# A change to a kernel

A Trainium2 kernel in raw Bass. Each change is traced through the code before it is run; then its result is given, and at the end why.

## The inputs

From the reference program:

~~~python
kernel_name = 'mk_decoder_postln_d1_seqx_r4_e786a2'
~~~

The reference program's inputs, by name, type and shape:

~~~text
x: float32 [16, 256, 256]
ctx_1024: float32 [16, 256, 256]
L0_attn_qkv_w: float32 [768, 256]
L0_attn_qkv_b: float32 [768]
L0_attn_proj_w: float32 [256, 256]
L0_attn_proj_b: float32 [256]
L0_xattn_Wq: float32 [256, 256]
L0_xattn_bq: float32 [256]
L0_xattn_Wk: float32 [256, 256]
L0_xattn_bk: float32 [256]
L0_xattn_Wv: float32 [256, 256]
L0_xattn_bv: float32 [256]
L0_ffn_gate_w: float32 [16, 256]
L0_ffn_w_gate_up: float32 [16, 256, 256]
L0_ffn_w_down: float32 [16, 128, 256]
L0_ffn_shared_w_gate: float32 [704, 256]
L0_ffn_shared_w_up: float32 [704, 256]
L0_ffn_shared_w_down: float32 [256, 704]
L0_ffn_shared_gate_w: float32 [1, 256]
~~~

## The kernel

This version passes the check below. Parts that the changes do not touch are left out, as marked.

~~~python
from contextlib import ExitStack
import numpy as np
import concourse.bass as bass
from concourse import mybir
P = 128
ALU = mybir.AluOpType
ACT = mybir.ActivationFunctionType
AX = mybir.AxisListType
F32 = mybir.dt.float32
F32R = mybir.dt.float32r
I32 = mybir.dt.int32
NB = 16
# ... lines 13 to 15 left out
HD = D // H
TT = N // P
KC = D // P
TILES = NB * TT
GH = 4
GROUPS = H // GH
HALF = H // 2
# ... lines 23 to 27 left out
E = 16
NR = E + 2
BLOCKS = 2 * NB * N // P + E - 1
CLEAR = -(-BLOCKS // NB)
LOG_P = P.bit_length() - 1
FF = 704
FC = -(-FF // P)
FF_PAD = FC * P
# ... lines 36 to 48 left out
class Pipeline:
    def __init__(self, first, loop0, loop1, last, users, count=NB):
        self.first, self.loop0, self.loop1, self.last, self.users, self.count = first, loop0, loop1, last, users, count
# ... lines 52 to 56 left out
        before = sum(0 <= i + u[2] < self.count for i in range(self.first, upto) for u in mine)
# ... lines 58 to 60 left out
    def steps(self, eng, body, shorter=0):
# ... lines 62 to 64 left out
        if loop1 > self.loop0:
            with eng.Fori(0, (loop1 - self.loop0) // 2) as j:
# ... lines 67 to 70 left out
def product(pe, out, lhs, rhs, chunks=KC):
    todo = [(c, l, r) for c in range(chunks) for l, r in ((0, 0), (1, 0), (0, 1))]
    for n, (c, l, r) in enumerate(todo):
        last = pe.matmul(out, lhs(l, c), rhs(r, c), start=(n == 0), stop=(n == len(todo) - 1))
# ... lines 75 to 77 left out
def self_attention(nc, a, heads_dram, stacks_dram, ident, expert_rows, w_sgu, w_sdn, low):
# ... lines 79 to 82 left out
    with ExitStack() as ctx:
        def sb(name, shape, dt=F32):
            return ctx.enter_context(nc.sbuf_tensor(name, [P] + shape, dt))
        def sem(name):
            return ctx.enter_context(nc.semaphore(name))
# ... lines 88 to 152 left out
        GU_PIECES, S_PIECES, S_FIRST = KC * 3, KC * 3 + FC // 2, 2
# ... lines 154 to 163 left out
        def spread(name, lo, hi):
            return a[name].rearrange("(o n) -> o n", o=1)[:, lo:hi].broadcast_to([P, hi - lo])
        block = ctx.enter_context(nc.Block())
        @block.sync
        def _(sp):
# ... lines 169 to 180 left out
            def parts_out(b, kind, parts, order, done):
                for slot, part in enumerate(order):
# ... lines 183 to 338 left out
        def _(act):
# ... lines 340 to 357 left out
            def step(i):
                p, s, t, x = i + 2, i, i - 1, i - 2
                if s.inside():
                    if s.n == 0:
                        act.wait_ge(rows_zero, 1)
                    act.dma_start(expert_rows.rearrange("(k p) d -> p k d", p=P)[:, s.n * CLEAR:(s.n + 1) * CLEAR, :],
                                  no_rows[:].unsqueeze(1).broadcast_to([P, CLEAR, D])).then_inc(rows_cleared, 16)
# ... lines 365 to 402 left out
        def _(dve):
            dve.wait_ge(weights_hi, KC + 1)
            for c in range(KC):
                hi = w_qkv[:, 0, c, 0:2 * D].bitcast(F32).rearrange("p (o d s) -> p o d s", d=HD, s=HALF)
                dve.tensor_tensor(w_qkv[:, 1, c, 0:2 * D].rearrange("p (o d s) -> p o d s", d=HD, s=HALF),
                                  by_dim(w_raw[:, c, 0:2 * D]), hi, ALU.subtract)
            dve.tensor_tensor(w_qkv[:, 1, :, 2 * D:3 * D], w_raw[:, :, 2 * D:3 * D], w_qkv[:, 0, :, 2 * D:3 * D].bitcast(F32),
                              ALU.subtract).then_inc(weights_lo, 1)
# ... lines 411 to 421 left out
            def table(v, tile):
                return v[:, tile].unsqueeze(2).broadcast_to([P, 2, KC, P])
            def rotate(out, src, tile):
                o, s, w, h = columns(out), columns(src), table(sin_e, tile), P // 2
                dve.tensor_tensor(o[:, :, :, 0:h], s[:, :, :, h:P], w[:, :, :, 0:h], ALU.mult)
                return dve.tensor_tensor(o[:, :, :, h:P], s[:, :, :, 0:h], w[:, :, :, h:P], ALU.mult)
            def times_cos(out, src, tile):
                return dve.tensor_tensor(columns(out), columns(src), table(cos_e, tile), ALU.mult)
            dve.wait_ge(tables_in, 5 * 16)
            for tile in range(TT):
                for wide, thin in ((cos_e, cos_t), (sin_e, sin_t)):
                    dve.tensor_copy(wide[:, tile].rearrange("p q (d s) -> p q d s", s=HALF),
                                    thin[:, tile].unsqueeze(3).broadcast_to([P, 2, HD, HALF])).then_inc(bias_step, 1)
# ... lines 435 to 437 left out
            for tile in range(TT):
# ... lines 439 to 441 left out
                dve.tensor_tensor(roped_b[:, tile], roped_b[:, tile], t2[:, 0], ALU.add).then_inc(bias_step, 1)
# ... lines 443 to 446 left out
            def lo_of(i, name, hl, hi_done, b):
                dve.wait_ge(hi_done, b.n + 1)
                bank = fetch(i, name)
                dve.tensor_tensor(hl[:, 1], bank.rearrange("p (c t) -> p c t", c=KC), hl[:, 0].bitcast(F32),
                                  ALU.subtract).then_inc(read[BANK[name]], 1)
# ... lines 452 to 457 left out
            def step(i):
                p, s, x = i + 2, i, i - 2
                for n in range(H):
                    if s.inside():
# ... lines 462 to 469 left out
                        dve.tensor_reduce(neg_m[c][:, :, row], ps_s[n % 2].rearrange("p (t k) -> p t k", t=TT),
                                          AX.X, ALU.max, negate=True).then_inc(max_done, 1)
# ... lines 472 to 475 left out
                    if n == 7 and p.inside():
# ... lines 477 to 479 left out
                        dve.tensor_tensor(v_aug[p.n % VS][:, :, :, 0:HD], bank.rearrange("p (t h d) -> p t h d", t=TT, d=HD),
                                          v_b.rearrange("p (h d) -> p h d", d=HD).unsqueeze(1).broadcast_to([P, TT, H, HD]),
                                          ALU.add).then_inc(read[BANK["V"]], 1)
# ... lines 483 to 488 left out
        def _(pool):
# ... lines 490 to 492 left out
            def step(i):
                p = i + 2
                if p.inside():
                    pool.wait_ge(x_hi, p.n + 1)
                    pool.tensor_tensor(x_hl[:, 1], xT[p.par][:], x_hl[:, 0].bitcast(F32), ALU.subtract).then_inc(x_lo, 1)
                    for tile in range(TT):
                        pool.wait_ge(read[BANK[f"QK{tile}"]], use(i, f"QK{tile}"))
                        pool.tensor_tensor(t1[:, tile], t1[:, tile], t2[:, tile], ALU.add).then_inc(rope_b, 1)
# ... lines 501 to 503 left out
                        pool.tensor_tensor(t1[:, tile], t1[:, tile], roped_b[:, tile], ALU.add).then_inc(roped, 1)
                j = i.n - S_FIRST - 1
                if 0 <= j < S_PIECES:
                    pool.wait_ge(s_hi, j + 1)
                    pool.tensor_tensor(shared_part(1, j), s_raw[j % 2][:], shared_part(0, j).bitcast(F32), ALU.subtract
                                       ).then_inc(s_lo, 1)
            pipe.steps(pool, step)
def cross_attention(nc, a, heads_dram, x2_all, x2T_hl, logits, ident):
# ... lines 512 to 515 left out
    with ExitStack() as ctx:
        def sb(name, shape, dt=F32):
            return ctx.enter_context(nc.sbuf_tensor(name, [P] + shape, dt))
        def sem(name):
            return ctx.enter_context(nc.semaphore(name))
# ... lines 521 to 542 left out
        mv = sb("mv", [2, TT, 2])
        var_e = sb("var_e", [2, TT])
        rstd = sb("rstd", [2, TT])
# ... lines 546 to 600 left out
        def spread(name):
            return a[name].rearrange("(o n) -> o n", o=1).broadcast_to([P, D])
        def one(ap, b, how):
# ... lines 604 to 606 left out
        def _(sp):
# ... lines 608 to 611 left out
            def load(b):
# ... lines 613 to 616 left out
                for t in range(TT):
                    sp.dma_start(heads[b.par][:, t], one(heads_in_dram, b, "o r d w -> r (o d) w")[t * P:(t + 1) * P, 0:HD + 1]
                                 ).then_inc(heads_in[b.par], 16)
                sp.dma_start(cT[b.par][:], cT_dram[:, :, bass.ds(b.n * N, N)]).then_inc(cT_in[b.par], 16)
                sp.dma_start(xr[b.par][:], one(x_dram, b, "o p t d -> p (o t) d")).then_inc(xr_in[b.par], 16)
# ... lines 622 to 709 left out
        def _(act):
# ... lines 711 to 722 left out
            def step(i):
# ... lines 724 to 731 left out
                if b.inside():
# ... lines 733 to 737 left out
                    for q in range(TT):
                        last = act.activation(p2[:, q, :], out[:, q * N:(q + 1) * N], ACT.Exp, bias=neg_m2[:, q:q + 1],
# ... lines 740 to 744 left out
                if s.inside():
# ... lines 746 to 749 left out
                    for e in range(KC):
                        last = act.activation(xk_f[:, e, :], out[:, e * N:(e + 1) * N], ACT.Identity, bias=xk_b[:, e:e + 1])
# ... lines 752 to 758 left out
                    for e in range(KC):
                        last = act.activation(xq_f[:, e, :], out[:, e * N:(e + 1) * N], ACT.Identity,
                                              bias=xq_b[:, e:e + 1], scale=float(D) ** -0.5)
# ... lines 762 to 769 left out
        def _(dve):
            dve.memset(minus_half[:], -0.5).then_inc(consts, 1)
            dve.wait_ge(tables_in, 4 * 16)
            dve.tensor_scalar(xq_b[:], xq_b[:], float(D) ** -0.5, None, ALU.mult).then_inc(consts, 1)
            for n, (_, dst, raw) in enumerate(staged):
                dve.wait_ge(weights_hi, n + 1)
                dve.tensor_tensor(dst[:, 1], raw, dst[:, 0].bitcast(F32), ALU.subtract).then_inc(weights_lo, 1)
# ... lines 777 to 779 left out
            def lo_of(i, name, hl, hi_done, b):
                dve.wait_ge(hi_done, b.n + 1)
                out = fetch(i, name)
                dve.tensor_tensor(hl[:, 1], out.rearrange("p (c t) -> p c t", c=KC), hl[:, 0].bitcast(F32),
                                  ALU.subtract).then_inc(read[bank[name]], 1)
            def norm_stats(which, v, b):
# ... lines 786 to 790 left out
                for q in range(TT):
                    last = dve.bn_aggr(mv[:, which, q, :], stats[:, which, q, :])
                last.then_inc(mv_done[which], 1)
            def norm_apply(which, v, b, done):
                dve.wait_ge(rstd_done[which], b.n + 1)
                dve.wait_ge(mv_done[which], b.n + 1)
                for q in range(TT):
                    dve.tensor_scalar(v[:, q, :], v[:, q, :], mv[:, which, q, 0:1], rstd[:, which, q:q + 1],
                                      ALU.subtract, ALU.mult).then_inc(done, 1)
            def heads_normed(b):
                dve.wait_ge(heads_in[b.par], 16 * TT * (b.turn + b.c // 2 + 1))
                dve.reciprocal(rec[:], heads[b.par][:, :, HD, :]).then_inc(rec_done, 1)
# ... lines 803 to 805 left out
                for t in range(TT):
                    last = dve.tensor_tensor(att[:, t].rearrange("p (d w) -> p d w", w=HD), heads[b.par][:, t, 0:HD, :],
                                             rec[:, t].unsqueeze(1).broadcast_to([P, HD, HD]), ALU.mult)
                last.then_inc(att_done, 1)
            def step(i):
# ... lines 811 to 815 left out
                if b.inside():
                    if b.least(1):
                        dve.wait_ge(read[bank["S2"]], use(i - 1, "S2"))
                    dve.tensor_reduce(neg_m2[:], fetch(i, "S2").rearrange("p (t k) -> p t k", t=TT), AX.X, ALU.max,
                                      negate=True).then_inc(max2_done, 1)
                if s.inside():
                    dve.wait_ge(xb_done, s.n + 1)
                    dve.tensor_tensor(x1[s.par][:], fetch(i, "PJ").rearrange("p (t d) -> p t d", t=TT), xb[:],
                                      ALU.add).then_inc(read[bank["PJ"]], 1)
                    dve.wait_ge(read[bank["PJ"]], use(i, "PJ"))
                    norm_stats(0, x1[s.par], s)
                if b.inside():
                    dve.wait_ge(read[bank["S2"]], use(i, "S2"))
                    dve.reciprocal(rec2[:], sum2[:]).then_inc(rec2_done, 1)
# ... lines 830 to 833 left out
                if b.inside():
# ... lines 835 to 838 left out
                    for q in range(TT):
                        last = dve.scalar_tensor_tensor(out=x2[:, q, :], in0=out[:, q * D:(q + 1) * D],
                                                        scalar=rec2[:, q:q + 1], in1=x1[b.par][:, q, :],
                                                        op0=ALU.mult, op1=ALU.add)
# ... lines 843 to 845 left out
                if s.inside():
                    lo_of(i, "X1T", x1_hl, x1_hi, s)
                    dve.tensor_tensor(xv[:], fetch(i, "XV").rearrange("p (t d) -> p t d", t=TT),
                                      xv_b[:].unsqueeze(1).broadcast_to([P, TT, D]), ALU.add).then_inc(read[bank["XV"]], 1)
# ... lines 850 to 856 left out
                if s.inside():
# ... lines 858 to 860 left out
                    dve.tensor_tensor(xq_hl[:, 1], xq_f[:], xq_hl[:, 0].bitcast(F32), ALU.subtract).then_inc(xq_lo, 1)
# ... lines 862 to 865 left out
        def _(pool):
            def norm_root(which, b):
# ... lines 868 to 871 left out
                pool.tensor_scalar(var_e[:, which], mv[:, which, :, 1], EPS, None, ALU.add).then_inc(var_done[which], 1)
                pool.wait_ge(var_done[which], b.n + 1)
                pool.tensor_tensor(rstd[:, which], var_e[:, which], minus_half[:], ALU.pow).then_inc(rstd_done[which], 1)
            def step(i):
                s, b = i, i - 1
                if s.inside():
                    pool.wait_ge(c_hi, s.n + 1)
                    pool.tensor_tensor(c_hl[:, 1], cT[s.par][:], c_hl[:, 0].bitcast(F32), ALU.subtract).then_inc(c_lo, 1)
# ... lines 880 to 882 left out
                    pool.tensor_tensor(xb[:], xr[s.par][:], pj_b[:].unsqueeze(1).broadcast_to([P, TT, D]), ALU.add).then_inc(xb_done, 1)
# ... lines 884 to 886 left out
                if s.inside():
                    pool.wait_ge(xk_hi, s.n + 1)
                    pool.tensor_tensor(xk_hl[:, 1], xk_f[:], xk_hl[:, 0].bitcast(F32), ALU.subtract).then_inc(xk_lo, 1)
            pool.wait_ge(tables_in, 4 * 16)
            pool.wait_ge(consts, 1)
            pipe.steps(pool, step)
def back_end(nc, a, logits, x2_all, x2T_hl, w_sgu, w_sdn, low, xs, ys, out, ident):
    GROUP = 512
# ... lines 895 to 905 stand in the diff
    PAIRS = TILES // 2
    with ExitStack() as ctx:
        def sb(name, shape, dt=F32):
            return ctx.enter_context(nc.sbuf_tensor(name, [P] + shape, dt))
        def sem(name):
            return ctx.enter_context(nc.semaphore(name))
        used = [0]
        def in_low(columns):
            used[0] += columns
            return low[:, used[0] - columns:used[0]]
        w_gu = sb("w_gu", [E, 2, KC, 2 * P], F32R)
        w_dn = sb("w_dn", [E, 2, D], F32R)
        pos = sb("pos", [2, TILES], I32)
        block_expert = sb("block_expert", [BLOCKS], I32)
        w_top = sb("w_top", [2, TILES])
        w_shared = in_low(TILES)
        tri = in_low(P)
        ones = in_low(P)
        falling = in_low(E)
        blocks = in_low(BLOCKS)
        top1 = in_low(TILES)
        top2 = in_low(TILES)
        first = in_low(TILES)
        count_i = sb("count_i", [E], I32)
        room = sb("room", [E])
        end = [sb(f"end{p}", [E]) for p in range(2)]
        ended = in_low(BLOCKS)
        gap = in_low(TILES)
        gap_exp = in_low(TILES)
        gate_exp = in_low(TILES)
        xg = [sb(f"xg{p}", [2, KC, GROUP], F32R) for p in range(2)]
        hid = [in_low(GROUP) for p in range(2)]
        hid_hl = [sb(f"hid_hl{p}", [2, GROUP], F32R) for p in range(2)]
        rows = [in_low(2 * D).rearrange("p (k d) -> p k d", k=2) for p in range(RING4)]
        stats = [in_low(6) for p in range(4)]
# ... lines 941 to 946 stand in the diff
        hit, rest, one1, one2, both, upto0, upto1, ranks = (
            on_down(n).rearrange("p (t e) -> p t e", e=E) for n in range(8))
        upto = [upto0, upto1]
        before = on_down(8, 3)[:, 0:BLOCKS * E].rearrange("p (b e) -> p b e", e=E)
        held = [on_down(HELD_AT + 2 * g, 2).rearrange("p (q d) -> p q d", d=D) for g in range(HELD)]
        moved = [w_gu[:, t // 2, t % 2].rearrange("p c n -> p (c n)").bitcast(F32).rearrange("p (k d) -> p k d", k=2)
                 for t in range(TILES)]
        xe = [row[:, 0, :] for row in rows]
# ... lines 955 to 961 left out
        ps_before = ps_gate[RANKS_AT % 2].rearrange("p (t e) -> p t e", e=E)
        ps_total = ps_up[RANKS_AT % 2].rearrange("p (t e) -> p t e", e=E)
# ... lines 964 to 967 left out
        routed = sem("routed")
        consts_set = sem("consts_set")
        gap_ready = sem("gap_ready")
        exps_done = sem("exps_done")
# ... lines 972 to 974 left out
        placed = sem("placed")
# ... lines 976 to 984 left out
        y_read = sem("y_read")
# ... lines 986 to 994 left out
        heT_full = sem("heT_full")
        heT_hi = sem("heT_hi")
        heT_lo = sem("heT_lo")
        ye_full = sem("ye_full")
        ye_done = sem("ye_done")
        added = sem("added")
        summed = sem("summed")
        stats_done = sem("f_stats_done")
# ... lines 1003 to 1008 stand in the diff
        xT_dram = x2T_hl.rearrange("q (c p) t -> p q c t", p=P)
        out_dram = out.rearrange("(t p) d -> p t d", p=P)
        xs_dram = xs.rearrange("(k p) d -> k p d", p=P)
        ys_dram = ys.rearrange("(k p) d -> k p d", p=P)
        gu_dram = a["w_gate_up"].rearrange("e (c p) n -> e p c n", p=P)
        dn_dram = a["w_down"].rearrange("e p n -> p e n")
        PIECES = E + E // 2
        def piece_source(n):
            return gu_dram[n] if n < E else dn_dram[:, 2 * (n - E):2 * (n - E) + 2, :]
        def piece(r, n):
            return w_gu[:, n, r] if n < E else w_dn[:, 2 * (n - E):2 * (n - E) + 2, r, :]
        def tile(t):
            return x2_all[:, t, :]
        def expert_steps(eng, body, ahead=0, before=None):
# ... lines 1023 to 1026 left out
                    before(turn, steps)
                for c in steps:
                    body(Step(turn, c, BY))
            run(0, range(start))
            with eng.Fori(0, turns) as j:
                run(j, range(start, start + BY))
            run(0, range(start + BY * turns, BLOCKS + 3 + ahead))
        SENT = 32 * TILES // RING4
        def sent(t):
# ... lines 1036 to 1041 stand in the diff
            return BY // RING4 * k.turn + k.c // RING4 + 1
        block = ctx.enter_context(nc.Block())
        @block.sync
        def _(sp):
            def load_group(g):
                if g >= 2:
                    sp.wait_ge(up_full, FC * (g - 1))
                for part in range(2):
                    sp.dma_start(xg[g % 2][:, part].bitcast(F32), xT_dram[:, part, :, g * GROUP:(g + 1) * GROUP]
                                 ).then_inc(xg_in[g % 2], 16)
            def load_raw(lo, hi):
                for n in range(lo, hi):
# ... lines 1054 to 1056 left out
            load_group(0)
            load_group(1)
            for dst, src in ((tri, a["tri"]), (falling, a["falling"]), (blocks, a["blocks"])):
                sp.dma_start(dst[:], src).then_inc(consts_in, 16)
            load_raw(0, 4)
            load_group(2)
            load_raw(4, 8)
            load_group(3)
            load_raw(8, 20)
# ... lines 1066 to 1072 stand in the diff
            def load_block(k):
                if k.least(RING4):
                    sp.wait_ge(xeT_full, k.n - RING4 + 1)
                sp.dma_start(xe[k.c % RING4][:], xs_dram[bass.ds(k.n, 1)].rearrange("o p d -> p (o d)")
                             ).then_inc(xe_in[k.c % RING4], 16)
            def step(k):
                if k.static and k.n == 0:
                    for b in range(RING4 - 1):
                        load_block(Step(0, b, BY))
                if there(k + 3):
                    load_block(k + 3)
                y = k - 4
                if there(y) and y.least(0):
                    sp.wait_ge(ye_done, y.n + 1)
# ... lines 1087 to 1092 stand in the diff
                sp.dma_start(out_dram[:, t, :], tile(t)).then_inc(out_done, 16)
            sp.wait_ge(out_done, 16 * TILES)
        @block.tensor
        def _(pe):
            def group(k):
                return 2 * k.turn + k.c // FC
            def hidden(k):
                f, buf = k.c % FC, k.c // FC % 2
                if f == 0:
                    pe.wait_ge(xg_in[buf], 32 * (k.turn + k.c // FC // 2 + 1))
                if k.least(2):
                    pe.wait_ge(silu_done, k.n - 1)
                if k.static and k.n == RANKS_AT:
# ... lines 1106 to 1112 left out
            def down(k):
                f = k.c % FC
                if f == 0 and k.least(FC):
                    pe.wait_ge(y_read, GT * group(k))
                pe.wait_ge(hid_lo, k.n + 1)
                for q in range(GT):
                    for n, (l, r) in enumerate(((0, 0), (1, 0), (0, 1))):
                        last = pe.matmul(ps_y[q][:, 0:D], hid_hl[k.c % 2][:, l, q * P:(q + 1) * P],
                                         w_sdn[:, r, f, :], start=(f == 0 and n == 0), stop=(f == FC - 1 and n == 2))
                if f == FC - 1:
                    last.then_inc(y_full, 1)
            def rank_counts():
# ... lines 1125 to 1127 left out
                pe.wait_ge(silu_done, RANKS_AT - 1)
                pe.wait_ge(hid_done, RANKS_AT - 1)
                pe.matmul(ps_before, tri[:], both, start=True, stop=True).then_inc(counted, 1)
                pe.matmul(ps_total, ones[:], both, start=True, stop=True).then_inc(counted, 1)
            def chunk(c, turn=0):
                k = Step(turn, c, 2 * FC)
                hidden(k)
                if k.least(1):
                    down(k - 1)
            for c in range(RANKS_AT):
                chunk(c)
# ... lines 1139 to 1148 stand in the diff
            pe.wait_ge(raw_lo, PIECES)
            expert = {}
            def load_experts(turn, steps):
                expert.clear()
                c0, c1 = max(steps[0] - 3, 0), min(steps[-1], BLOCKS)
                _, values = nc.values_load_multi_w_load_instructions(
                    block_expert[0:1, bass.ds(BY * turn + c0, c1 - c0)], engines=[mybir.EngineType.PE], min_val=0, max_val=E - 1,
                    skip_runtime_bounds_check_because="routing clamps the ids to 0 .. E - 1 on the chip")
# ... lines 1157 to 1190 left out
            hidden(Step(0, FIRST_LATE))
            for c in range(FIRST_LATE + 1, CHUNKS):
                chunk(c)
            down(Step(0, CHUNKS - 1))
        @block.scalar
        def _(act):
            def silu(c):
                act.wait_ge(gate_full, c + 1)
                if c >= 2:
                    act.wait_ge(hid_lo, c - 1)
                act.activation(hid[c % 2][:], ps_gate[c % 2][:, :], ACT.Silu).then_inc(silu_done, 1)
            def hi(c):
                act.wait_ge(hid_done, c + 1)
                if c >= 2:
                    act.wait_ge(up_full, c)
                act.copy(hid_hl[c % 2][:, 0], hid[c % 2][:]).then_inc(hid_hi, 1)
            def split(n):
                if n >= PIECES:
                    return
                act.wait_ge(raw_in[n % RING4], 16 * (n // RING4 + 1))
                if n == E:
                    act.wait_ge(placed, 1)
                    act.wait_ge(held_added, GT * HELD)
                act.copy(piece(0, n), rows[n % RING4][:]).then_inc(raw_hi, 1)
            def chunks(lo, hi_):
                for c in range(lo, hi_):
                    silu(c)
# ... lines 1218 to 1224 stand in the diff
                    if c >= SPLIT_AT:
                        split(2 * (c - SPLIT_AT) + 1)
            chunks(0, FIRST_LATE)
            def step(k):
                if there(k):
                    act.wait_ge(xeT_full, k.n + 1)
                    if k.least(2):
                        act.wait_ge(gu_full, k.n - 1)
# ... lines 1233 to 1235 left out
                    act.wait_ge(gu_full, b.n + 1)
                    if b.least(2):
                        act.wait_ge(heT_full, b.n - 1)
                    act.activation(he[b.c % 2][:], ps_gu[b.c % 2][:, 0:P], ACT.Silu).then_inc(he_silu, 1)
                b = k - 2
                if b.least(0) and there(b):
                    act.wait_ge(heT_full, b.n + 1)
                    if b.least(2):
# ... lines 1244 to 1250 stand in the diff
                return v[:].unsqueeze(2).broadcast_to([P, TILES, E])
            expert_logits = logits[:, :, 0:E]
            fall = falling[:].unsqueeze(1).broadcast_to([P, TILES, E])
            def best():
                dve.wait_ge(consts_in, 3 * 16)
                dve.tensor_reduce(top1[:], expert_logits, AX.X, ALU.max).then_inc(routed, 1)
                dve.wait_ge(routed, 1)
                dve.tensor_tensor(hit, expert_logits, each(top1), ALU.is_equal).then_inc(routed, 1)
                dve.wait_ge(routed, 2)
                dve.tensor_tensor(hit, hit, fall, ALU.mult).then_inc(routed, 1)
                dve.wait_ge(routed, 3)
                dve.tensor_reduce(first[:], hit, AX.X, ALU.max).then_inc(routed, 1)
                dve.wait_ge(routed, 4)
                dve.tensor_tensor(one1, fall, each(first), ALU.is_equal).then_inc(routed, 1)
            def second_best():
                dve.wait_ge(routed, 5)
                dve.scalar_tensor_tensor(out=rest, in0=one1, scalar=-3.0e38, in1=expert_logits, op0=ALU.mult,
                                         op1=ALU.add).then_inc(routed, 1)
                dve.wait_ge(routed, 6)
                dve.tensor_reduce(top2[:], rest, AX.X, ALU.max).then_inc(routed, 1)
                dve.wait_ge(routed, 7)
                dve.tensor_tensor(gap[:], top2[:], top1[:], ALU.subtract).then_inc(gap_ready, 1)
                dve.tensor_tensor(hit, rest, each(top2), ALU.is_equal).then_inc(routed, 1)
            def chosen():
                dve.wait_ge(routed, 8)
                dve.tensor_tensor(hit, hit, fall, ALU.mult).then_inc(routed, 1)
                dve.wait_ge(routed, 9)
                dve.tensor_reduce(first[:], hit, AX.X, ALU.max).then_inc(routed, 1)
                dve.wait_ge(routed, 10)
                dve.tensor_tensor(one2, fall, each(first), ALU.is_equal).then_inc(routed, 1)
                dve.wait_ge(routed, 11)
                dve.tensor_tensor(both, one1, one2, ALU.add).then_inc(both_ready, 1)
            def counts():
                dve.wait_ge(counted, 2)
# ... lines 1285 to 1310 stand in the diff
                dve.tensor_copy(count_i[:], at[:, TILES - 1]).then_inc(routed, 1)
                dve.wait_ge(routed, n + 2)
                dve.tensor_scalar(count_i[:], count_i[:], P - 1, None, ALU.add).then_inc(routed, 1)
                dve.wait_ge(routed, n + 3)
                dve.tensor_scalar(count_i[:], count_i[:], LOG_P, None, ALU.logical_shift_right).then_inc(routed, 1)
                dve.wait_ge(routed, n + 4)
# ... lines 1317 to 1323 stand in the diff
                    step, src, dst = 1 << n, end[n % 2], end[1 - n % 2]
                    dve.wait_ge(routed, ROOMS + n)
# ... lines 1326 to 1352 stand in the diff
            def hold(g):
                dve.wait_ge(y_full, g + 1)
                for q in range(GT):
                    dve.tensor_scalar(held[g][:, q, :], ps_y[q][:, 0:D], w_shared[:, GT * g + q:GT * g + q + 1], None,
                                      ALU.mult).then_inc(y_read, 1)
            def add_held(g):
                rows_sent(g)
                dve.wait_ge(y_read, GT * (g + 1))
                for q in range(GT):
                    t = GT * g + q
                    dve.tensor_tensor(tile(t), tile(t), held[g][:, q, :], ALU.add).then_inc(held_added, 1)
            def outputs(g):
                dve.wait_ge(y_full, g + 1)
                rows_sent(g)
                for q in range(GT):
                    t = GT * g + q
                    dve.scalar_tensor_tensor(out=tile(t), in0=ps_y[q][:, 0:D], scalar=w_shared[:, t:t + 1], in1=tile(t),
                                             op0=ALU.mult, op1=ALU.add).then_inc(y_read, 1)
            def lo(n):
                if n < PIECES:
                    dve.wait_ge(raw_hi, n + 1)
                    dve.tensor_tensor(piece(1, n), rows[n % RING4][:], piece(0, n).bitcast(F32), ALU.subtract).then_inc(raw_lo, 1)
            def gated(c):
                dve.wait_ge(silu_done, c + 1)
                dve.wait_ge(up_full, c + 1)
                dve.tensor_tensor(hid[c % 2][:], hid[c % 2][:], ps_up[c % 2][:, :], ALU.mult).then_inc(hid_done, 1)
# ... lines 1379 to 1384 stand in the diff
                    lo(2 * (c - SPLIT_AT))
# ... lines 1386 to 1416 stand in the diff
                    add_held(1)
            outputs(EARLY - 1)
            def step(k):
                if there(k):
                    dve.wait_ge(xeT_hi, k.n + 1)
                    dve.tensor_tensor(xeT_hl[k.c % 2][:, 1], ps_xeT[k.c % 2][:, 0:D].rearrange("p (c t) -> p c t", c=KC),
                                      xeT_hl[k.c % 2][:, 0].bitcast(F32), ALU.subtract).then_inc(xeT_lo, 1)
                b = k - 1
                if b.least(0) and there(b):
                    dve.wait_ge(he_silu, b.n + 1)
                    dve.tensor_tensor(he[b.c % 2][:], he[b.c % 2][:], ps_gu[b.c % 2][:, P:2 * P], ALU.mult).then_inc(he_done, 1)
                b = k - 2
                if b.least(0) and there(b):
                    dve.wait_ge(heT_hi, b.n + 1)
                    dve.tensor_tensor(heT_hl[b.c % 2][:, 1], ps_heT[b.c % 2][:, 0:P], heT_hl[b.c % 2][:, 0].bitcast(F32),
                                      ALU.subtract).then_inc(heT_lo, 1)
                b = k - 3
                if b.least(0) and there(b):
                    dve.wait_ge(ye_full, b.n + 1)
                    if b.least(RING4):
                        dve.wait_ge(ye_out[b.c % RING4], 16 * uses(b) - 16)
                    dve.tensor_copy(ye[b.c % RING4][:], ps_ye[b.c % 2][:, 0:D]).then_inc(ye_done, 1)
            expert_steps(dve, step)
            def combine(m):
                pair = (2 * m, 2 * m + 1)
                for t in pair:
                    dve.wait_ge(rows_moved[t % RING4], fetched(t))
                for k, done in ((0, added), (1, summed)):
                    for t in pair:
                        if k:
                            dve.wait_ge(added, t + 1)
                        dve.scalar_tensor_tensor(out=tile(t), in0=moved[t][:, k, :], scalar=w_top[:, k, t:t + 1], in1=tile(t),
                                                 op0=ALU.mult, op1=ALU.add).then_inc(done, 1)
                for t in pair:
                    dve.wait_ge(summed, t + 1)
                    apart(dve, met)
                    dve.bn_stats(stats[t % 4][:], tile(t)).then_inc(stats_done, 1)
                if m >= 2:
                    dve.wait_ge(rstd_done, m - 1)
                for t in pair:
# ... lines 1457 to 1486 stand in the diff
            pool.memset(minus_half[:], -0.5).then_inc(consts_set, 1)
            pool.wait_ge(consts_set, 2)
            pool.wait_ge(placed, 1)
            for t in range(TILES):
                if t >= RING4:
                    pool.wait_ge(rows_moved[t % RING4], sent(t - RING4))
                for k in range(2):
                    pool.indirect_dma_start(out=xs, out_offset=bass.IndirectOffsetOnAxis(ap=pos[:, k, t:t + 1], axis=0),
                                            in_=tile(t), in_offset=None).then_inc(rows_moved[t % RING4], 16)
            for p in range(RING4):
                pool.wait_ge(ye_out[p], 16 * ((BLOCKS - p + RING4 - 1) // RING4))
            def gather(m):
                for t in (2 * m, 2 * m + 1):
                    if t >= RING4:
                        pool.wait_ge(rows_moved[t % RING4], fetched(t - RING4))
                    for k in range(2):
                        pool.indirect_dma_start(out=moved[t][:, k, :], out_offset=None, in_=ys,
                                                in_offset=bass.IndirectOffsetOnAxis(ap=pos[:, k, t:t + 1], axis=0)
# ... lines 1505 to 1510 stand in the diff
                pool.tensor_tensor(rstd[m % 2][:], var_e[m % 2][:], minus_half[:], ALU.pow).then_inc(rstd_done, 1)
            for m in range(PAIRS):
                gather(m)
                if m >= 3:
                    root(m - 3)
            for m in range(PAIRS - 3, PAIRS):
                root(m)
def layer(nc, a, out):
# ... lines 1519 to 1525 left out
    with ExitStack() as ctx:
# ... lines 1527 to 1531 left out
        w_sdn = sb("w_sdn", [2, FC, D], F32R)
        self_attention(nc, a, heads, stacks, ident, xs, w_sgu, w_sdn, low)
        logits = sb("logits", [TILES, NR])
        x2_all = sb("x2_all", [TILES, D])
        cross_attention(nc, a, heads, x2_all, x2T_hl, logits, ident)
        back_end(nc, a, logits, x2_all, x2T_hl, w_sgu, w_sdn, low, xs, ys, out, ident)
def host_arrays(v):
    f = {k: np.ascontiguousarray(x) for k, x in v.items()}
    out = {
# ... lines 1541 to 1553 left out
        "routerT": np.ascontiguousarray(np.concatenate(
            [f["L0_ffn_gate_w"], f["L0_ffn_shared_gate_w"], np.zeros((P - E - 1, D), np.float32)]).T),
# ... lines 1556 to 1560 left out
    scale = np.array([HD ** -0.5, 1.0], np.float32)[None, :, None]
    out["cos"] = np.ascontiguousarray(np.cos(angle)[:, None, :] * scale)
    out["sin"] = np.ascontiguousarray((np.sin(angle) * sign)[:, None, :] * scale)
# ... lines 1564 to 1572 left out
    out["falling"] = np.tile(np.arange(E, 0, -1, dtype=np.float32), (P, 1))
# ... lines 1574 to 1585 left out
~~~

## The check

Each version is built for the chip and then run in the instruction-level simulator with its race detector on. The run must end, and the outputs must be finite and agree with the reference within bounds. A version can fail by a data race, a semaphore race, a deadlock, NaN or inf, wrong values, a read of memory that it has not written, or a refusal by the build. The simulator fills memory that was never written with NaN and refuses most reads of bytes that still belong to an earlier tile. The race detector takes semaphore waits and drains, with what follows from them, as order. Queue order serves between TensorE's matmuls and transposes, except in the row-tile case below; on another engine it does not order a compute instruction's write after an earlier compute instruction's read, whatever the distance. It also counts as data races, when nothing orders them, two engines on one PSUM bank and 32-partition quadrant, reads included; two matmuls from different row tiles of one tiling mode into one bank and quadrant; and two Pool instructions in which different Q7 cores both read or both write the same 16 partitions, the cores being counted from each operand's start partition. A wait on an engine's compute instruction covers its earlier compute instructions. Most reads of SBUF or PSUM bytes last written under another tensor's name are refused, padding included.

## Change 1, to the kernel above

~~~diff
--- before.py
+++ after.py
@@ -895,11 +895,12 @@
     GT = GROUP // P
     GROUPS_ALL = TILES // GT
     CHUNKS = FC * GROUPS_ALL
-    EARLY = 5
+    EARLY = 4
     HELD = 2
     FIRST_LATE = FC * EARLY
-    RANKS_AT = 4
-    SPLIT_AT = 10
+    RANKS_AT = 2
+    EXPS_AT = 2
+    SPLIT_AT = 8
     RING4 = 4
     BY = 16
     HELD_AT = 11
@@ -941,6 +942,7 @@
         mv = [in_low(4).rearrange("p (t v) -> p t v", t=2) for p in range(2)]
         var_e = [in_low(2) for p in range(2)]
         rstd = [in_low(2) for p in range(2)]
+        shift = [in_low(2) for p in range(2)]
         minus_half = sb("f_minus_half", [2])
         def on_down(at, count=1):
             return w_dn[:, at:at + count].rearrange("p e r n -> p (e r n)").bitcast(F32)
@@ -1003,6 +1005,7 @@
         mv_done = sem("f_mv_done")
         var_done = sem("f_var_done")
         rstd_done = sem("f_rstd_done")
+        shifted = sem("f_shifted")
         normed = sem("normed")
         out_done = sem("out_done")
         met = sem("h_met")
@@ -1036,6 +1039,8 @@
             return 32 * (t // RING4 + 1)
         def fetched(t):
             return SENT + sent(t)
+        def combined_at(c):
+            return max(0, min((4 * (c - FIRST_LATE) - 4) // 5, GT * (c // FC) // 2, PAIRS))
         def there(k):
             return not k.static or 0 <= k.n < BLOCKS
         def uses(k):
@@ -1066,7 +1071,6 @@
             load_group(4)
             load_raw(20, PIECES)
             load_group(5)
-            load_group(6)
             sp.wait_ge(raw_lo, PIECES)
             for p in range(RING4):
                 sp.wait_ge(rows_moved[p], SENT)
@@ -1087,6 +1091,7 @@
                     sp.dma_start(ys_dram[bass.ds(y.n, 1)].rearrange("o p d -> p (o d)"), ye[y.c % RING4][:]
                                  ).then_inc(ye_out[y.c % RING4], 16)
             expert_steps(sp, step, 1)
+            load_group(6)
             load_group(7)
             for t in range(TILES):
                 sp.wait_ge(normed, t + 1)
@@ -1139,10 +1144,8 @@
             rank_counts()
             down(Step(0, RANKS_AT - 1))
             hidden(Step(0, RANKS_AT))
-            chunk(RANKS_AT + 1)
-            with pe.Fori(0, EARLY // 2) as j:
-                for c in range(2 * FC):
-                    chunk(FC + c, j)
+            for c in range(RANKS_AT + 1, FIRST_LATE):
+                chunk(c)
             down(Step(0, FIRST_LATE - 1))
             pe.wait_ge(hid_done, FIRST_LATE)
             pe.wait_ge(y_read, GT * EARLY)
@@ -1218,7 +1221,7 @@
                     if c >= SPLIT_AT:
                         split(2 * (c - SPLIT_AT))
                     hi(c)
-                    if c == RANKS_AT - 2:
+                    if c == EXPS_AT:
                         act.wait_ge(gap_ready, 1)
                         act.activation(gap_exp[:], gap[:], ACT.Exp).then_inc(exps_done, 1)
                         act.activation(gate_exp[:], logits[:, :, E], ACT.Exp, scale=-1.0).then_inc(exps_done, 1)
@@ -1244,7 +1247,20 @@
                         act.wait_ge(ye_full, b.n - 1)
                     act.copy(heT_hl[b.c % 2][:, 0], ps_heT[b.c % 2][:, 0:P]).then_inc(heT_hi, 1)
             expert_steps(act, step)
-            chunks(FIRST_LATE, CHUNKS)
+            def norm(m):
+                act.wait_ge(shifted, m + 1)
+                for t in (2 * m, 2 * m + 1):
+                    act.activation(tile(t), tile(t), ACT.Identity, bias=shift[m % 2][:, t % 2:t % 2 + 1],
+                                   scale=rstd[m % 2][:, t % 2:t % 2 + 1]).then_inc(normed, 1)
+            m = 0
+            for c in range(FIRST_LATE, CHUNKS):
+                silu(c)
+                hi(c)
+                while m + 1 < combined_at(c):
+                    norm(m)
+                    m += 1
+            for m in range(m, PAIRS):
+                norm(m)
         @block.vector
         def _(dve):
             def each(v):
@@ -1285,26 +1301,18 @@
                 dve.tensor_copy(upto[0], ps_total).then_inc(counts_read, 1)
                 dve.wait_ge(counts_read, 1)
                 dve.tensor_tensor(ranks, ps_before, upto[0], ALU.subtract).then_inc(counts_read, 1)
-            def shares():
-                dve.wait_ge(exps_done, 2)
-                dve.tensor_scalar(top1[:], gap_exp[:], 1.0, None, ALU.add).then_inc(routed, 1)
-                dve.tensor_scalar(top2[:], gate_exp[:], 1.0, None, ALU.add).then_inc(routed, 1)
-                dve.wait_ge(routed, 13)
-                dve.reciprocal(w_top[:, 0], top1[:]).then_inc(routed, 1)
-                dve.reciprocal(w_shared[:], top2[:]).then_inc(routed, 1)
-                dve.wait_ge(routed, 15)
-                dve.tensor_tensor(w_top[:, 1], w_top[:, 0], gap_exp[:], ALU.mult).then_inc(routed, 1)
+            CHOSEN = 11
             STEPS = TILES.bit_length() - 1
             def over_tiles(lo, hi):
                 for n in range(lo, hi):
                     step, src, dst = 1 << n, upto[n % 2], upto[1 - n % 2]
                     if n:
-                        dve.wait_ge(routed, 16 + n)
+                        dve.wait_ge(routed, CHOSEN + n)
                     dve.tensor_copy(dst[:, 0:step], src[:, 0:step])
                     dve.tensor_tensor(dst[:, step:], src[:, step:], src[:, 0:TILES - step], ALU.add).then_inc(routed, 1)
             def rooms():
                 at = upto[STEPS % 2]
-                n = 16 + STEPS
+                n = CHOSEN + STEPS
                 dve.wait_ge(routed, n)
                 dve.wait_ge(counts_read, 2)
                 dve.tensor_tensor(ranks, ranks, at, ALU.add).then_inc(routed, 1)
@@ -1317,7 +1325,7 @@
                 dve.tensor_copy(room[:], count_i[:]).then_inc(routed, 1)
                 dve.wait_ge(routed, n + 5)
                 dve.tensor_copy(end[0][:], room[:]).then_inc(routed, 1)
-            ROOMS = 16 + STEPS + 6
+            ROOMS = CHOSEN + STEPS + 6
             E_STEPS = E.bit_length() - 1
             def ends():
                 for n in range(E_STEPS):
@@ -1326,27 +1334,42 @@
                     dve.tensor_copy(dst[:, 0:step], src[:, 0:step])
                     dve.tensor_tensor(dst[:, step:], src[:, step:], src[:, 0:E - step], ALU.add).then_inc(routed, 1)
             ENDS = ROOMS + E_STEPS
+            def places():
+                last = end[E_STEPS % 2]
+                dve.wait_ge(routed, ENDS)
+                dve.tensor_tensor(room[:], last[:], room[:], ALU.subtract).then_inc(routed, 1)
+                dve.wait_ge(routed, ENDS + 1)
+                dve.tensor_scalar(room[:], room[:], float(P), None, ALU.mult).then_inc(routed, 1)
+                dve.wait_ge(routed, ENDS + 2)
+                dve.tensor_tensor(ranks, ranks, room[:].unsqueeze(1).broadcast_to([P, TILES, E]), ALU.add).then_inc(routed, 1)
+                dve.wait_ge(routed, ENDS + 3)
+                for k, one in enumerate((one1, one2)):
+                    dve.tensor_tensor(one, one, ranks, ALU.mult).then_inc(routed, 1)
+                    dve.wait_ge(routed, ENDS + 4 + 2 * k)
+                    dve.tensor_reduce((top1, top2)[k][:], one, AX.X, ALU.add).then_inc(routed, 1)
+                    dve.wait_ge(routed, ENDS + 5 + 2 * k)
+                    last = dve.tensor_copy(pos[:, k], (top1, top2)[k][:])
+                last.then_inc(placed, 1)
+            PLACES = ENDS + 7
+            def shares():
+                dve.wait_ge(exps_done, 2)
+                dve.wait_ge(placed, 1)
+                dve.tensor_scalar(top1[:], gap_exp[:], 1.0, None, ALU.add).then_inc(routed, 1)
+                dve.tensor_scalar(top2[:], gate_exp[:], 1.0, None, ALU.add).then_inc(routed, 1)
+                dve.wait_ge(routed, PLACES + 2)
+                dve.reciprocal(w_top[:, 0], top1[:]).then_inc(routed, 1)
+                dve.reciprocal(w_shared[:], top2[:]).then_inc(routed, 1)
+                dve.wait_ge(routed, PLACES + 4)
+                dve.tensor_tensor(w_top[:, 1], w_top[:, 0], gap_exp[:], ALU.mult).then_inc(routed, 1)
+            SHARES = PLACES + 5
             def experts_of_blocks():
                 last = end[E_STEPS % 2]
-                dve.wait_ge(routed, ENDS)
                 dve.tensor_tensor(before, last[:].unsqueeze(1).broadcast_to([P, BLOCKS, E]),
                                   blocks[:].unsqueeze(2).broadcast_to([P, BLOCKS, E]), ALU.is_le).then_inc(routed, 1)
-                dve.tensor_tensor(room[:], last[:], room[:], ALU.subtract).then_inc(routed, 1)
-                dve.wait_ge(routed, ENDS + 2)
+                dve.wait_ge(routed, SHARES + 1)
                 dve.tensor_reduce(ended[:], before, AX.X, ALU.add).then_inc(routed, 1)
-                dve.tensor_scalar(room[:], room[:], float(P), None, ALU.mult).then_inc(routed, 1)
-                dve.wait_ge(routed, ENDS + 4)
+                dve.wait_ge(routed, SHARES + 2)
                 dve.tensor_scalar(block_expert[:], ended[:], float(E - 1), None, ALU.min).then_inc(routed, 1)
-            def places():
-                dve.tensor_tensor(ranks, ranks, room[:].unsqueeze(1).broadcast_to([P, TILES, E]), ALU.add).then_inc(routed, 1)
-                dve.wait_ge(routed, ENDS + 6)
-                for k, one in enumerate((one1, one2)):
-                    dve.tensor_tensor(one, one, ranks, ALU.mult).then_inc(routed, 1)
-                    dve.wait_ge(routed, ENDS + 7 + 2 * k)
-                    dve.tensor_reduce((top1, top2)[k][:], one, AX.X, ALU.add).then_inc(routed, 1)
-                    dve.wait_ge(routed, ENDS + 8 + 2 * k)
-                    last = dve.tensor_copy(pos[:, k], (top1, top2)[k][:])
-                last.then_inc(placed, 1)
             def rows_sent(g):
                 for t in range(GT * g, GT * (g + 1)):
                     dve.wait_ge(rows_moved[t % RING4], sent(t))
@@ -1379,6 +1402,9 @@
             def hidden_lo(c):
                 dve.wait_ge(hid_hi, c + 1)
                 dve.tensor_tensor(hid_hl[c % 2][:, 1], hid[c % 2][:], hid_hl[c % 2][:, 0].bitcast(F32), ALU.subtract).then_inc(hid_lo, 1)
+            best()
+            second_best()
+            chosen()
             for c in range(FIRST_LATE):
                 gated(c)
                 if c >= SPLIT_AT:
@@ -1386,31 +1412,24 @@
                 hidden_lo(c)
                 if c >= SPLIT_AT:
                     lo(2 * (c - SPLIT_AT) + 1)
-                if c == 0:
-                    best()
-                if c == 1:
-                    second_best()
-                if c == 2:
-                    chosen()
                 if c == RANKS_AT - 1:
                     counts()
+                if c == 2:
+                    over_tiles(0, STEPS)
+                if c == 3:
+                    rooms()
+                    ends()
                 if c == 4:
+                    places()
+                if c == 5:
                     shares()
-                    over_tiles(0, 2)
-                if c == 5:
-                    over_tiles(2, STEPS)
                 if c > 0 and c % FC == 0:
                     if c // FC - 1 < HELD:
                         hold(c // FC - 1)
                     else:
                         outputs(c // FC - 1)
-                if c == 6:
-                    rooms()
                 if c == 7:
-                    ends()
                     experts_of_blocks()
-                if c == 8:
-                    places()
                 if c == 14:
                     add_held(0)
                 if c == 17:
@@ -1457,30 +1476,31 @@
                     dve.wait_ge(stats_done, t + 1)
                     apart(dve, met)
                     dve.bn_aggr(mv[m % 2][:, t % 2, :], stats[t % 4][:]).then_inc(mv_done, 1)
-            def norm(m):
+            def shifts(m):
                 dve.wait_ge(mv_done, 2 * m + 2)
                 dve.wait_ge(rstd_done, m + 1)
-                for t in (2 * m, 2 * m + 1):
-                    dve.tensor_scalar(tile(t), tile(t), mv[m % 2][:, t % 2, 0:1], rstd[m % 2][:, t % 2:t % 2 + 1], ALU.subtract,
-                                      ALU.mult).then_inc(normed, 1)
+                if m >= 2:
+                    dve.wait_ge(normed, 2 * m - 2)
+                dve.scalar_tensor_tensor(out=shift[m % 2][:], in0=mv[m % 2][:, :, 0], scalar=-1.0, in1=rstd[m % 2][:],
+                                         op0=ALU.mult, op1=ALU.mult).then_inc(shifted, 1)
             m = 0
             for c in range(FIRST_LATE, CHUNKS):
                 gated(c)
                 hidden_lo(c)
                 if c > FIRST_LATE and c % FC == 0:
                     outputs(c // FC - 1)
-                if 4 * (c - FIRST_LATE) >= 5 * m + 8 and 2 * m + 2 <= GT * (c // FC):
+                while m < combined_at(c):
                     combine(m)
                     if m:
-                        norm(m - 1)
+                        shifts(m - 1)
                     m += 1
             outputs(GROUPS_ALL - 1)
             for n in range(GT):
                 dve.wait_ge(y_read, GT * GROUPS_ALL - GT + n + 1)
             for m in range(m, PAIRS):
                 combine(m)
-                norm(m - 1)
-            norm(PAIRS - 1)
+                shifts(m - 1)
+            shifts(PAIRS - 1)
         @block.gpsimd
         def _(pool):
             pool.memset(ones[:], 1.0).then_inc(consts_set, 1)
@@ -1505,6 +1525,8 @@
                                                 ).then_inc(rows_moved[t % RING4], 16)
             def root(m):
                 pool.wait_ge(mv_done, 2 * m + 2)
+                if m >= 2:
+                    pool.wait_ge(normed, 2 * m - 2)
                 apart(pool, met)
                 pool.tensor_scalar(var_e[m % 2][:], mv[m % 2][:, :, 1], EPS, None, ALU.add).then_inc(var_done, 1)
                 pool.wait_ge(var_done, m + 1)
~~~

### Trace

**Step 1. Hunks, in order.**
1. `EARLY` 5 to 4, `RANKS_AT` 4 to 2, new `EXPS_AT = 2`, `SPLIT_AT` 10 to 8. These alter chunk positions on PE, ACT and DVE.
2. `shift`, two buffers of 2 columns from `low`.
3. Semaphore `shifted`.
4. `combined_at(c)`, a schedule function.
5. `load_group(6)` moves after `expert_steps` on SP.
6. PE: the `Fori` over chunks becomes unrolled `chunk(c)`.
7. ACT: the exps sit at `EXPS_AT`.
8. ACT: the late chunks gain `norm(m)`, which writes `tile(t)` and increments `normed`.
9. DVE: `shares`, `places` and `experts_of_blocks` are reordered and the `routed` counts renumbered.
10. DVE: `best`, `second_best` and `chosen` go before the loop, and the other routing pieces move to c = 1 to 7.
11. DVE: `norm` becomes `shifts`, and combines follow `combined_at`.
12. Pool: `root` waits on `normed`.

**Step 2. Constants.** `FF = 704` gives `FC = 6`. `GROUP = 512` gives `GT = 4`. Groups 0 to 7 are loaded, so `GROUPS_ALL = 8`, `TILES = 32`, `CHUNKS = 48` and `PAIRS = 16`. `FIRST_LATE` goes from 30 to 24. `PIECES = 16 + 8 = 24`, and with `SPLIT_AT = 8` two pieces per chunk fill c = 8 to 19, inside the 24 early chunks.

**Step 3. Does the rank product at chunk 2 have its bank free?** `RANKS_AT % 2` is 0, as before, so `ps_before` is `ps_gate[0]` and `ps_total` is `ps_up[0]`. PE waits `silu_done` 1 and `hid_done` 1, which cover ACT's and DVE's reads of chunk 0. `both` comes from `chosen()`, which now runs before any chunk. The wait on `both_ready` and the one inside `hidden` at `RANKS_AT` are on left-out lines. DVE reaches `counts()` after `hidden_lo(1)`; PE gets to `rank_counts()` after `down(0)`, which needs only `hid_lo` 1. No cycle there.

**Step 4. Do the `routed` numbers agree?** `best` gives 1 to 5, `second_best` 6 to 8, `chosen` 9 to 11, so `CHOSEN = 11`. `STEPS = 5`: `over_tiles` gives 12 to 16, and at n = 1 it waits 12. `rooms` starts with n = 16 and makes six increments, to 22 = `ROOMS`. `ends` gives 23 to 26 = `ENDS`. `places` gives 27, 28, 29, then 30 and 31 for k = 0 (waits `ENDS + 4`, `ENDS + 5`) and 32 and 33 for k = 1; `PLACES = 33`. `shares` gives 34 to 38, with waits 35 and 37; `SHARES = 38`. `experts_of_blocks` waits 39 and 40. All match, and only DVE increments `routed`.

**Step 5. Reuse of `top1` and `top2`.** `places` overwrites them after the read for `gap`. That read precedes the increment to `routed` 8, which `chosen` waits for, so it is covered. `shares` overwrites them after the copies into `pos`; `dve.wait_ge(placed, 1)` orders both copies first. `w_shared`, finished at c = 5, precedes `hold(0)` at c = 6; the last wait in `shares` is issued after the reciprocals, on 37, which covers them.

**Step 6. PE unrolled.** At c = 12 the wait is `32 * (0 + 1 + 1) = 64` on `xg_in[0]`, the second load of that buffer. At c = 23, buffer 1, it is also 64. `down` at c = 6 waits `y_read` for `GT * 1 = 4`, which `hold(0)` supplies at DVE's c = 6. Group numbers agree with the old loop form.

**Step 7. Is the earlier start of the splits compatible with what `split` waits for?** In `split`, at `n == E` (16):
`act.wait_ge(placed, 1)` and `act.wait_ge(held_added, GT * HELD)`, which is 8.
ACT issues `split(2 * (c - SPLIT_AT))` between `silu(c)` and `hi(c)`. Formerly n = 16 fell at c = 18. Now 2 * (16 - 8) = 16, so it falls at c = 16.

`held_added` is incremented only in `add_held(g)`, four times a call. DVE's loop has `if c == 14: add_held(0)` and `if c == 17: add_held(1)`, both unchanged. After c = 14 the count is 4; it becomes 8 only within DVE's c = 17.

**Step 8. Following both engines at c = 16.** ACT: `silu(16)` completes, then `split(16)` waits. `placed` is met, having been set at c = 4. `held_added` stands at 4 and must be 8. ACT's `hi(16)`, `silu(17)` and everything later are behind this wait on its strict FIFO queue.

DVE at c = 16: `gated(16)` waits `silu_done` 17, which is met. Then `lo(2 * (16 - 8))` is `lo(16)`, waiting `raw_hi` 17. Pieces 0 to 15 made `raw_hi` 16; the seventeenth increment is the copy behind ACT's blocked wait. DVE stops there and never reaches c = 17.

Even without that wait, `hidden_lo(16)` needs `hid_hi` 17 from `hi(16)`, also blocked. So ACT waits for DVE's `add_held(1)` and DVE waits for ACT's piece 16. No timing removes this cycle. In the former placement `add_held(1)` at c = 17 preceded the split at c = 18.

**Step 9. Does something stop the run before c = 16?** SP: `load_raw(4, 8)` depends on pieces split at c = 8 and 9, ahead of `load_group(3)`, whose data are needed at chunk 18; `load_group(2)` waits `up_full` 6 and serves chunk 12. These lead up to c = 16 without a cycle. `add_held(0)` at c = 14 waits `rows_sent(0)` and needs scatters of tiles 0 to 3, which Pool starts once `placed` is set. That too is reachable. The growth of `low` is four columns; its size is on a left-out line.

**Step 10. The remaining places, briefly.** `shifts` reads `mv[:, :, 0]` and `rstd` in SBUF and writes `shift`, guarded for m >= 2 by `normed >= 2m - 2`, which means pair m - 2 is normalised. ACT's `norm` waits `shifted` m + 1, and that wait follows the statistics, so the in-place write to `tile(t)` comes after their reads. `root` has the same `normed` guard before a new `rstd`. The last phase also moves `load_group(6)` behind the experts; its buffer 0 use starts at chunk 36, after that load. None of this executes before the stop at c = 16.

**Step 11. Weighing.** One fault was found, certain on every schedule: moving `SPLIT_AT` to 8 puts piece 16 one chunk before `add_held(1)`, while its wait needs all eight held additions. Nothing printed ahead of it looks racy or refused. The forecast is that ACT and DVE stop against each other at chunk 16, and the remaining engines stall behind them.

Verdict before the run: it deadlocks (chance of passing: 3 in 100).

### Result

The version deadlocked.

~~~text
DeadlockException: Deadlock detected!
simulate(): machine quiescent with 33 timeline(s) still parked — deadlock:
  core 0 I-10781: parked on SemWait { wait: SyncWait { sync_type: semaphore, id: 212, ant_name: Some("held_added"), wait_mode: sem_ge_imm, wait_value: Some(8), wait_reg: None }, receive_overhead_ns: 8 }
  core 0 I-11590: parked on SemWait { wait: SyncWait { sync_type: semaphore, id: 202, ant_name: Some("raw_hi"), wait_mode: sem_ge_imm, wait_value: Some(17), wait_reg: None }, receive_overhead_ns: 7 }
  core 0 I-12801: parked on SemWait { wait: SyncWait { sync_type: semaphore, id: 231, ant_name: Some("ye_out0"), wait_mode: sem_ge_imm, wait_value: Some(320), wait_reg: None }, receive_overhead_ns: 8 }
  core 0 I-7031: parked on SemWait { wait: SyncWait { sync_type: semaphore, id: 203, ant_name: Some("raw_lo"), wait_mode: sem_ge_imm, wait_value: Some(17), wait_reg: None }, receive_overhead_ns: 0 }
  core 0 I-7920: parked on SemWait { wait: SyncWait { sync_type: semaphore, id: 220, ant_name: Some("hid_lo"), wait_mode: sem_ge_imm, wait_value: Some(17), wait_reg: None }, receive_overhead_ns: 29 }
[cut]
~~~

## Trying a fix

Step 8 found this fault: `held_added` 8 is ACT's wait before piece 16, `raw_hi` 17 DVE's in `lo(16)`. `add_held(1)` must precede c = 16. Another ordering slip: at c = 42 `combine(12)` reads tiles 24 and 25 straight after `outputs(6)`, without waiting on `y_read`.

~~~diff
--- before.py
+++ after.py
@@ -1433,5 +1433,5 @@
                 if c == 14:
                     add_held(0)
-                if c == 17:
+                if c == 15:
                     add_held(1)
             outputs(EARLY - 1)
@@ -1490,4 +1490,5 @@
                 if c > FIRST_LATE and c % FC == 0:
                     outputs(c // FC - 1)
+                    dve.wait_ge(y_read, GT * (c // FC))
                 while m < combined_at(c):
                     combine(m)
~~~

At c = 15 `hold(1)` has run and the scatters need only `placed`, so `held_added` reaches 8 before ACT's piece 16 and the cycle opens. The `y_read` wait counts 28 at c = 42, all from earlier DVE instructions, so it cannot block and orders the writes before `combine(12)`. No space is added. The remaining risk is a fault in the late phase, never yet reached, especially around `apart` and other left-out lines. Chance of passing: 77 in 100.

The patched version passed the check.

The run confirms that the deadlock is cured and that the late phase passes; it was not run on a chip. The added `y_read` wait was not tested alone, and orders more than needed at c = 30 and 36. `add_held(1)` gives up two chunks of slack for the scatters. The forecast's "the scatters need only `placed`" is false: Pool also waits on `consts_set` and, from tile 4, `rows_moved`.

## Why change 1 failed

A wait inside work moved to an earlier chunk must be met by instructions that do not need that work; the code gives the rule. Before the change `SPLIT_AT = 10` put piece 16 at chunk 18, after `add_held(1)`, and at c = 42 only pairs up to 8 could be combined. A chip would hang too: the Trainium skill's "Debugging Trainium Hangs" lists unsatisfiable semaphore waits as a cause.

The trace in hindsight. Steps 7 and 8 decided it. One sentence of step 6 is false: `hidden` waits on `xg_in` only where `f == 0`, so buffer 1's wait for 64 stands at c = 18 and there is none at c = 23; the verdict does not rest on it. Step 3 rested partly on left-out lines (the wait on `both_ready`), and step 9 on the unseen body of `load_raw` and on the size of `low`. The failing run settles step 9's doubt up to chunk 16, since both engines reached it, but nothing in step 10. The patched version ran the shifts, the norms and the late `load_group(6)` and passed. Step 10 left the late reads in `combine` unexamined: at c = 42 tiles 24 and 25 are read right after `outputs(6)` writes them. The patch orders those reads, and no run showed what happens without that wait.

To carry over. When a constant shifts one engine's work to an earlier loop trip, recompute the trip of every wait inside that work and check that the engine supplying it gets there without first needing the shifted work.
